# A change to a kernel

A Trainium2 kernel in raw Bass. Each change is traced through the code before it is run; then its result is given, and at the end why.

## The inputs

The reference program's inputs, by name, type and shape:

~~~text
x: float32 [1250, 1024]
src: int32 [20000]
dst: int32 [20000]
L0_gnn_W: float32 [1024, 1024]
L0_gnn_b: float32 [1024]
L0_mix_Wq: float32 [1024, 1024]
L0_mix_bq: float32 [1024]
L0_mix_Wk: float32 [1024, 1024]
L0_mix_bk: float32 [1024]
L0_mix_Wv: float32 [1024, 1024]
L0_mix_bv: float32 [1024]
L0_mix_Wo: float32 [1024, 1024]
L0_mix_bo: float32 [1024]
L0_mix_P: float32 [16, 64, 64]
L0_ffn_Wg: float32 [8, 1024, 128]
L0_ffn_Wu: float32 [8, 1024, 128]
L0_ffn_Wd: float32 [8, 128, 1024]
L0_ffn_Wr: float32 [1024, 8]
L0_ffn_temperature: float32 [1]
~~~

## The kernel

This version passes the check below. Parts that the changes do not touch are left out, as marked.

~~~python
from contextlib import ExitStack
import concourse.bass as bass
import numpy as np
from concourse import mybir
F32 = mybir.dt.float32
F32R = mybir.dt.float32r
F16 = mybir.dt.float16
I32 = mybir.dt.int32
ALU = mybir.AluOpType
ACT = mybir.ActivationFunctionType
AX_X = mybir.AxisListType.X
RMAX = bass.bass_isa.ReduceOp.max
P = 128
N = 1250
D = 1024
NT = (N + P - 1) // P
NP = NT * P
KC = D // P
W = D // 2
BANK = 512
HD = 64
E_EDGES = 20000
NCH = (E_EDGES + 4 * P - 1) // (4 * P) * 4
NEXP = 8
EPS = 1e-5
EXACT_COUNT = 4096
ZONE_LOW = -1.31100973754
ZONE_HIGH = 1.1e-7
LOGIT_MIN = -80.0
CENTER = 0.36787944117144233
WIN = 32
NWIN = NP // WIN
SRCG = NP // 4
NCHX = NCH + WIN
SHIFT = SRCG - WIN
RING = 12
# ... lines 37 to 44 stand in the diff
    done = 0
    for s in range(FIRST_WIN_STEP, last):
        goal = total * (s + 1 - FIRST_WIN_STEP) / (last - FIRST_WIN_STEP)
        steps[s] = []
        while w < NWIN and (done < goal - 2 or s == last - 1):
            steps[s].append(w)
            done += SHARE[w] + 1
            w += 1
    return steps
WINDOWS = _window_steps()
def _job_ids():
    names = []
    for hf in range(2):
        for t in range(NT):
            names.append(("v", hf, t))
            if 1 <= t <= KC:
                names.append(("fold", hf, t - 1))
        for t in range(NT):
            names.append(("k", hf, t))
            if hf == 1 and 1 <= t <= KC:
                names.append(("fold", 2, t - 1))
    for j in range(24):
        names.append(("q", j))
        names.append(("fold", 3, j) if j < KC else ("m", (j - KC) // 2, (j - KC) % 2))
    for hf in range(2):
        for t in range(NT):
            names.append(("h", hf, t))
    return {n: k for k, n in enumerate(names)}
JOB = _job_ids()
JOBS_DVE = {n: k for k, n in enumerate(n for n in JOB if n[0] != "q")}
JOB_NAMES = list(JOB)
OX = 16512
OXL = OX + 40960
OW0 = OXL + 40960
OW1 = OW0 + 32768
OH = OW1 + 32768
OS = OH + 40960
OC = OS + 21536
OY = OH + 30720
OP = OY + 20480
TOP = 229368
def gps_layer(nc, x, src, dst, wk_nat, wq_nat, pbd, bk_col, bq_col, wv_pan, bv, wh_pan, bh, wo_t, bo,
              wgu_pan, wd_pan, wr_t, temp, out):
    ctx = ExitStack()
    with ctx:
        def at(name, shape, dt, off):
            return nc.alloc_sbuf_tensor_at(name, shape, dt, offset=off)
        def sem(name):
            return ctx.enter_context(nc.semaphore(name))
        def dram(name, shape, dt=F32):
            return nc.dram_tensor(name, shape, dt, kind="Internal").ap()
        size = {F32: 4, F32R: 4, I32: 4, F16: 2}
        def lay_out(items, start, stop):
            tensors = []
            for name, shape, dt in items:
                tensors.append(at(name, shape, dt, start))
                start += (int(np.prod(shape[1:])) * size[dt] + 31) // 32 * 32
            assert start <= stop, (items[0][0], start - stop)
            return tensors
        qT_d = dram("qT_d", [2, KC, P, NP])
        m_d = dram("m_d", [2, 2, P, KC, W])
        c_d = dram("c_d", [NT, P, NP])
        x1_d = dram("x1_d", [NT, P, D])
        fb_d = dram("fb_d", [1, D])
        wx_d = dram("wx_d", [NEXP, NP])
        (ident, wr, wrs, zlog, wexp, dis, vscale, tmp_t, flag, degi, lnw, stats0, bqf, ones8) = lay_out((
            ("ident", [P, P], F32), ("wr", [P, KC * NEXP], F32), ("wrs", [P, KC, 2 * NEXP], F32R),
            ("zlog", [P, NT * NEXP], F32), ("wexp", [P, NT * NEXP], F32), ("dis", [P, NT], F32),
            ("vscale", [P, NT], F32), ("tmp_t", [P, 2], F32), ("flag", [P, 1], I32), ("degi", [P, 2], F32),
            ("lnw", [P, 2, 20], F32), ("stats0", [P, NT, 12], F32), ("bqf", [P, KC], F32),
            ("ones8", [2 * NEXP, NEXP], F32)), OC, TOP)
        xnH = at("xnH", [P, KC, NP], F32R, OX)
        xnL = at("xnL", [P, KC, NP], F32R, OXL)
        wH = [at(f"w{k}_hi", [P, KC, W], F32R, (OW0, OW1)[k]) for k in range(2)]
        wL = [at(f"w{k}_lo", [P, KC, W], F32R, (OW0, OW1)[k] + 16384) for k in range(2)]
        wR = [at(f"w{k}_raw", [P, KC, W], F32, (OW0, OW1)[k] + 16384) for k in range(2)]
        vst = at("vst", [P, NT, W], F32, OH)
        pbd_s = at("pbd_s", [P, KC, P], F32, OH + 20480)
        foldin = at("foldin", [P, 2, 4, P], F32, OH + 24576)
        kvF0 = at("kvF0", [P, 4, P], F32, OH + 28672)
        fbrow = at("fbrow", [1, D], F32, OH + 4 * 2048)
        srcI, dstI, d5I, d31I, d5F, d31F, srcF, srcG, dmin, cmin, cmax, cin, cx, row4 = lay_out((
            ("srcI", [P, NCH], I32), ("dstI", [P, NCH], I32), ("d5I", [P, NCH], I32), ("d31I", [P, NCH], I32),
            ("d5F", [P, NCH], F32), ("d31F", [P, NCH], F32), ("srcF", [P, NCH], F32), ("srcG", [P, NCH], F32),
            ("dmin", [P, NCH], F32), ("cmin", [P, 2], F32), ("cmax", [P, 2], F32), ("cin", [P, 2, NWIN], F32),
            ("cx", [P, 2, 2, NWIN], F32), ("row4", [1, 3, NWIN], F32)), OH + 6 * 2048, OH + 20480)
        xb = at("xb", [P, 3, D], F32, OY)
        xn = at("xn", [P, 2, D], F32, OY + 12288)
        hot1, hot2, cw, ktmp, rest1, rest2 = lay_out((
            ("hot1", [P, RING, P], F16), ("hot2", [P, RING, SRCG], F16), ("cw", [P, 3, SRCG], F32),
            ("ktmp", [P, 2, W], F32), ("rest1", [P, 2, P], F16), ("rest2", [P, 2, SRCG], F16)), OY, OP)
        (iota, iotaW, key1, key2, id16, idq, shifted, qmask, rowid, chunk, first2, share, rng, bvb, kbb, bkc, bqc,
         acc) = lay_out((
            ("iota", [P, SRCG], F16), ("iotaW", [P, NWIN], F32), ("key1", [P, NCHX], F32),
            ("key2", [P, NCHX], F32), ("id16", [P, P], F16), ("idq", [P, 4, P], F16),
            ("shifted", [P, SHIFT + 3 * WIN + SRCG], F16), ("qmask", [P, 4], F32), ("rowid", [P, NT], F32),
# ... lines 141 to 153 stand in the diff
        kvF1 = at("kvF1", [P, 4, P], F32, OH + 16384)
        dtmp = at("dtmp", [P, 4, NT], F32, OH + 18432)
        hH0 = at("hH0", [P, NT, W], F32R, OH)
        hL0 = at("hL0", [P, NT, W], F32R, OH + 20480)
        bhb = at("bhb", [P, D], F32, OS + 16896)
        htmp = at("htmp", [P, 2, W], F32, OS + 4096)
        qsetH = [at("qs0H", [P, KC, P], F32R, OS + 8192), at("qs1H", [P, KC, P], F32R, OXL + 20480),
                 at("qs2H", [P, KC, P], F32R, OW0 + 20480)]
        qsetL = [at("qs0L", [P, KC, P], F32R, OS + 12288), at("qs1L", [P, KC, P], F32R, OXL + 24576),
                 at("qs2L", [P, KC, P], F32R, OW0 + 24576)]
        xh = at("xh", [P, 3, W], F32, OXL + 28672)
        bob = [at("bob0", [P, W], F32, OXL + 34816), at("bob1", [P, W], F32, OW0 + 28672)]
        coff = [OX + 20480, OX + 30720, OW0, OW0 + 10240]
        cR = [at(f"cR{k}", [P, NT, P], F32, coff[k]) for k in range(4)]
        cL = [at(f"cL{k}", [P, NT, P], F32R, coff[k]) for k in range(4)]
        cH = [at(f"cH{k}", [P, NT, P], F32R, coff[k] + 5120) for k in range(4)]
        xz = at("xz", [P, D], F32, OS + 8192)
        xt = [at(f"xt{k}", [P, D], F32, OS + (0, 4096, 16384)[k]) for k in range(3)]
        x2H0 = at("x2H0", [P, 4, NP], F32R, OH)
        x2L0 = at("x2L0", [P, 4, NP], F32R, OH + 20480)
        zTs, route_t, route_s, wT = lay_out((
            ("zTs", [2 * NEXP, NP], F32), ("route_t", [P, 9, NT * NEXP], F32), ("route_s", [P, 2, NT], F32),
            ("wT", [NT * NEXP, P], F32)), OW0, OW0 + 10240)
        r_inh, r_dist, r_zone, r_w, r_fb, r_c, r_eq, r_rank, r_mask = (route_t[:, k, :] for k in range(9))
        r_s, r_none = (route_s[:, k, :] for k in range(2))
        guR = at("guR", [P, 2, 2, KC, P], F32, OW1)
        guL = at("guL", [P, 2, 2, KC, P], F32R, OW1)
# ... lines 181 to 189 stand in the diff
        d1R = at("d1R", [P, KC, W], F32, OH)
        d1L = at("d1L", [P, KC, W], F32R, OH)
        d1H = at("d1H", [P, KC, W], F32R, OH + 16384)
        ob = at("ob", [P, 4, W], F32, OX + 20480)
        def x2H(kc):
            return x2H0[:, kc, :] if kc < 4 else xnH[:, kc, :]
        def x2L(kc):
            return x2L0[:, kc, :] if kc < 4 else xnL[:, kc, :]
        def hT(e):
            if e < 4:
                return xnH[:, e, :], xnL[:, e, :]
            return (hTw[:, e - 4, 0, :], hTw[:, e - 4, 1, :]) if e < 7 else (hT7[:, 0, :], hT7[:, 1, :])
        ps = nc.alloc_psum_tensor("ps", [P, 8 * BANK], F32)
        def bank(b, n=BANK):
            return ps[:, b * BANK:b * BANK + n]
        def job_bank(name):
            return bank(2 + JOB[name] % 3)
        PAIR = ((0, 1), (5, 6), (2, 3), (4, 7))
        D_BANK = (0, 1, 5, 6, 2, 3, 4, 7)
        in_x = [sem(f"in_x{k}") for k in range(3)]
        in_w = [[sem(f"in_w{k}_{piece}") for piece in range(4)] for k in range(2)]
        in_const = sem("in_const")
        in_bias = sem("in_bias")
        in_edges = sem("in_edges")
        in_fold = [sem(f"in_fold{k}") for k in range(2)]
        in_bv = sem("in_bv")
        in_kb = sem("in_kb")
        fb_st = sem("fb_st")
        c_st = [sem(f"c_st{k}") for k in range(3)]
        q_st = [sem(f"q_st{k}") for k in range(3)]
        in_wo = [sem(f"in_wo{k}") for k in range(2)]
        m_st = [sem(f"m_st{k}") for k in range(2)]
        in_bh = sem("in_bh")
        in_m = [sem(f"in_m{k}") for k in range(2)]
        in_q = [sem(f"in_q{k}") for k in range(2)]
        in_c = [sem(f"in_c{k}") for k in range(2)]
        in_bo = sem("in_bo")
        in_xh = [sem(f"in_xh{k}") for k in range(3)]
        in_rest = [sem(f"in_rest{k}") for k in range(3)]
        in_sum = [sem(f"in_sum{k}") for k in range(3)]
        x1_st = [sem(f"x1_st{k}") for k in range(3)]
        wx_st = sem("wx_st")
        in_wb = [sem(f"in_wb{k}") for k in range(2)]
        in_gu = [[sem(f"in_gu{k}_{g}") for g in range(2)] for k in range(2)]
        in_d = [sem(f"in_d{k}") for k in range(6)]
        in_o = [sem(f"in_o{k}") for k in range(4)]
        o_st = [sem(f"o_st{k}") for k in range(4)]
        ident_ok = sem("ident_ok")
        consts = sem("consts")
# ... lines 239 to 260 left out
        acc_step = sem("acc_step")
# ... lines 262 to 311 left out
        pads = sem("pads")
# ... lines 313 to 330 left out
        def _(sp):
# ... lines 332 to 346 left out
            def store_window(w):
                t, k = w // 4, w % 4 * WIN
                sp.wait_ge(win_out, w + 1)
                sp.dma_start(c_d[t][k:k + WIN, :].rearrange("j (g c) -> g j c", g=4), cw[:, w % 3, :])\
                  .then_inc(c_st[w % 3], 16)
# ... lines 352 to 355 left out
            sp.dma_start(bvb[:], bv[:, 0:W].to_broadcast([P, W])).then_inc(in_bv, 16)
            sp.dma_start(wr[:], wr_t).then_inc(in_bias, 16)
            sp.dma_start(tmp_t[:, 0:1], temp.to_broadcast([P, 1])).then_inc(in_bias, 16)
# ... lines 359 to 363 left out
            sp.dma_start(kbb[:], fb_d[:, 0:W].to_broadcast([P, W])).then_inc(in_kb, 16)
# ... lines 365 to 371 left out
            sp.dma_start(bvb[:], bv[:, W:D].to_broadcast([P, W])).then_inc(in_bv, 16)
# ... lines 373 to 378 left out
            sp.dma_start(kbb[:], fb_d[:, W:D].to_broadcast([P, W])).then_inc(in_kb, 16)
# ... lines 380 to 399 left out
            def store_m(g, h):
                k = 2 * g + h
                sp.wait_ge(*drained(("m", g, h)))
                sp.dma_start(m_d[h, 0, :, g, :], mH[:, k % 2, :].bitcast(F32)).then_inc(m_st[k % 2], 16)
                sp.dma_start(m_d[h, 1, :, g, :], mL[:, k % 2, :].bitcast(F32)).then_inc(m_st[k % 2], 16)
            def store_q(j):
                m, c = j // 3, j % 3
                first, last = CHUNKS[c][0], CHUNKS[c][0] + QW[c]
                sp.wait_ge(q_lo, j + 1)
                sp.dma_start(qT_d[0, m, :, first:last], qH[c][:, 0:QW[c]].bitcast(F32)).then_inc(q_st[c], 16)
                sp.dma_start(qT_d[1, m, :, first:last], qL[c][:, 0:QW[c]].bitcast(F32)).then_inc(q_st[c], 16)
# ... lines 411 to 414 left out
            sp.dma_start(bhb[:], bh.to_broadcast([P, D])).then_inc(in_bh, 16)
# ... lines 416 to 452 left out
            for w in range(NWIN - 3, NWIN):
                sp.wait_ge(c_st[w % 3], 16 * (w // 3 + 1))
# ... lines 455 to 478 left out
            def load_gu(e):
                p = e % 2
                if e >= 2:
                    sp.wait_ge(up_mm, 3 * (e - 1))
                for g in range(2):
                    source = wgu_pan[e // 4, g].rearrange("q (k n) -> q k n", n=W)[:, :, e % 4 * P:(e % 4 + 1) * P]
                    sp.dma_start(guR[:, p, g], source).then_inc(in_gu[p][g], 16)
            sp.wait_ge(*made(("h", 1, NT - 1)))
            load_c(0)
            load_q(1)
            load_half(0)
            sp.dma_start(bob[0][:], bo[:, 0:W].to_broadcast([P, W])).then_inc(in_bo, 16)
            load_c(1)
            load_half(1)
            load_half(2)
            for i in range(2 * NT):
                t = i - NT
                if i + 2 < 2 * NT:
                    load_q(i + 2)
                if i == NT - 1:
                    sp.dma_start(bob[1][:], bo[:, W:D].to_broadcast([P, W])).then_inc(in_bo, 16)
                if 1 <= i <= NT:
                    store_half(i - 1)
                elif i > NT:
                    store_full(t - 1)
                if 1 <= i and i + 1 < 2 * NT:
                    load_c(i + 1)
                if 2 <= i < NT - 1:
                    load_half(i + 1)
                if 1 <= i <= 4:
                    load_m(1, i - 1)
                if i == 5:
                    sp.wait_ge(h_lo, 2 * NT)
                if 5 <= i < 8:
                    load_rest(i - 5)
                if i == NT:
                    load_sum(1)
                    load_sum(2)
                if i == NT + 1:
                    load_sum(0)
                if t >= 2 and t + 1 < NT:
                    load_rest(t + 1)
                    load_sum(t + 1)
                if i + 2 >= 2 * NT:
                    sp.wait_ge(g_done, 2 * NT)
                    load_gu(i + 2 - 2 * NT)
            store_full(NT - 1)
            def load_wb(n):
                e, c = n // 3, n % 3
# ... lines 528 to 534 stand in the diff
                sp.dma_start(d0R[k][:], wd_pan[0].rearrange("q (k n) -> q k n", n=W)[:, 4 * k:4 * k + 4, :])\
                  .then_inc(in_d[k], 16)
            sp.wait_ge(wT_out, 1)
            sp.dma_start(wx_d.rearrange("e (t n) -> t e n", t=NT), wT[:]).then_inc(wx_st, 16)
            sp.wait_ge(wx_st, 16)
            for n in range(24):
                if n == 23:
                    load_d0(0)
                load_wb(n)
                e = n // 3
                if n % 3 == 2 and e + 2 < NEXP:
                    load_gu(e + 2)
            def load_o(d):
                hf, t = d // NT, d % NT
                if d >= 4:
                    sp.wait_ge(o_st[d % 4], 16 * (d // 4))
                sp.dma_start(ob[:, d % 4, :], x1_d[t][:, hf * W:(hf + 1) * W]).then_inc(in_o[d % 4], 16)
            load_d0(1)
            for k in range(3):
                sp.wait_ge(x1_st[k], 16 * (8, 6, 6)[k])
            for d in range(4):
                load_o(d)
            for piece in range(4):
                cols = slice(2 * piece, 2 * piece + 2)
                sp.dma_start(d1R[:, cols, :], wd_pan[1].rearrange("q (k n) -> q k n", n=W)[:, cols, :]).then_inc(in_d[2 + piece], 16)
            for d in range(2 * NT):
                hf, t = d // NT, d % NT
                sp.wait_ge(d_dr, d + 1)
                sp.dma_start(out[t][:, hf * W:(hf + 1) * W], ob[:, d % 4, :]).then_inc(o_st[d % 4], 16)
                if d + 4 < 2 * NT:
                    load_o(d + 4)
            for k in range(4):
                sp.wait_ge(o_st[k], 16 * 5)
        @block.gpsimd
        def _(pool):
            for m in (ident, id16):
                pool.memset(m[:], 0.0).then_inc(ident_ok, 1)
            pool.wait_ge(ident_ok, 2)
            for m in (ident, id16):
                pool.affine_select(out=m[:], in_=m[:], compare_op=ALU.not_equal, fill=1.0, base=0,
                                   pattern=[[-1, P]], channel_multiplier=1).then_inc(ident_ok, 1)
            split = [0]
            def panel_lo(k, pieces=range(4)):
                for piece in pieces:
                    kcs = slice(2 * piece, 2 * piece + 2)
                    split[0] += 1
                    pool.wait_ge(pan_hi, split[0])
                    pool.tensor_tensor(wL[k][:, kcs, :], wR[k][:, kcs, :], wH[k][:, kcs, :].bitcast(F32),
                                       ALU.subtract).then_inc(pan_lo, 1)
            panel_lo(0)
            for m, value in ((idq, 0.0), (shifted, 0.0), (acc, 0.0), (qmask, 1.0), (key1, -1.0), (key2, -1.0),
                             (cmin, 1000.0), (cmax, -1.0), (kvF0, 0.0), (ones8, 0.0)):
                pool.memset(m[:], value).then_inc(consts, 1)
            pool.wait_ge(consts, 10)
            pool.wait_ge(ident_ok, 4)
            pool.affine_select(out=shifted[:], in_=shifted[:], compare_op=ALU.not_equal, fill=1.0, base=SHIFT,
                               pattern=[[-1, SHIFT + 3 * WIN + SRCG]], channel_multiplier=1).then_inc(consts, 1)
            pool.affine_select(out=qmask[:], in_=qmask[:], compare_op=ALU.is_ge, fill=0.0, base=0,
                               pattern=[[-WIN, 4]], channel_multiplier=1).then_inc(consts, 1)
            pool.wait_ge(consts, 12)
            pool.affine_select(out=qmask[:], in_=qmask[:], compare_op=ALU.is_ge, fill=0.0, base=WIN - 1,
                               pattern=[[WIN, 4]], channel_multiplier=-1).then_inc(consts, 1)
            pool.wait_ge(consts, 13)
            pool.tensor_tensor(idq[:], id16[:].unsqueeze(1).to_broadcast([P, 4, P]),
                               qmask[:].unsqueeze(2).to_broadcast([P, 4, P]), ALU.mult).then_inc(consts, 1)
            for m, pattern, base, channel in ((iota[:], [[1, SRCG]], 0, 0), (iotaW[:], [[1, NWIN]], 0, 0),
                                              (rowid[:], [[P, NT]], 0, 1), (chunk[:, :, 0], [[P, 2]], -1000, 1),
                                              (chunk[:, :, 1], [[P, 2]], 1, 1)):
                pool.iota(m, pattern, base=base, channel_multiplier=channel,
                          allow_small_or_imprecise_dtypes=True).then_inc(consts, 1)
            w = 0
            for n in sorted(set(SHARE), reverse=True):
                pool.memset(share[:, w:w + SHARE.count(n)], float(n)).then_inc(consts, 1)
                w += SHARE.count(n)
            for base in (0, -NEXP):
                pool.affine_select(out=ones8[:], in_=ones8[:], compare_op=ALU.not_equal, fill=1.0, base=base,
                                   pattern=[[-1, NEXP]], channel_multiplier=1).then_inc(wrs_ok, 1)
                pool.wait_ge(wrs_ok, 1 if base == 0 else 2)
            pool.wait_ge(in_bias, 32)
            wr3 = wr[:].rearrange("q (k e) -> q k e", e=NEXP)
            pool.tensor_copy(wrs[:, :, 0:NEXP], wr3).then_inc(wrs_ok, 1)
            pool.wait_ge(wrs_ok, 3)
            pool.tensor_tensor(wrs[:, :, NEXP:2 * NEXP], wr3, wrs[:, :, 0:NEXP].bitcast(F32), ALU.subtract)\
                .then_inc(wrs_ok, 1)
            panel_lo(0)
            for w in range(NWIN):
                if w:
                    pool.wait_ge(acc_step, w)
                pool.wait_ge(win_out, w + 1)
                pool.tensor_tensor(acc[:], acc[:], cw[:, w % 3, :], ALU.add).then_inc(acc_step, 1)
            def q_low(j):
                c, n = j % 3, CHUNKS[j % 3][1] - CHUNKS[j % 3][0]
                pool.wait_ge(q_hi, j + 1)
                pool.tensor_tensor(qL[c][:, 0:n], qF[c][:, 0:n], qH[c][:, 0:n].bitcast(F32), ALU.subtract)\
                    .then_inc(q_lo, 1)
            def wo_low(g):
                pool.wait_ge(wo_hi, g + 1)
                pool.tensor_tensor(woL[g % 2][:], woR[g % 2][:], woH[g % 2][:].bitcast(F32), ALU.subtract)\
                    .then_inc(wo_lo, 1)
# ... lines 634 to 641 stand in the diff
                if j == 2:
                    pool.wait_ge(pads, 3)
                q_low(j)
                if j >= KC and (j - KC) % 2 == 1 and (j - KC) // 2 + 2 < KC:
                    wo_low((j - KC) // 2 + 2)
                if j == 2:
                    pool.wait_ge(dg_max, 1)
                    pool.partition_all_reduce(degi[:, 1:2], degi[:, 0:1], P, RMAX).then_inc(dg_max, 1)
                if 14 <= j < 18:
                    panel_lo(0, (j - 14,))
            panel_lo(1)
            def add_bias(i):
                hf, t = i // NT, i % NT
                pool.wait_ge(in_bo, 16 * (hf + 1))
                if hf:
                    pool.wait_ge(in_rest[t % 3], 16 * (t // 3 + 1))
                    pool.tensor_tensor(xt[t % 3][:, W:D], xt[t % 3][:, W:D], bob[1][:], ALU.add).then_inc(x_in, 1)
                else:
                    pool.wait_ge(in_xh[t % 3], 16 * (t // 3 + 1))
                    pool.tensor_tensor(xh[:, t % 3, :], xh[:, t % 3, :], bob[0][:], ALU.add).then_inc(x_in, 1)
            def count_low(i):
                k = i // NT * 2 + i % 2
                pool.wait_ge(c_hi, i + 1)
                pool.tensor_tensor(cL[k][:], cR[k][:], cH[k][:].bitcast(F32), ALU.subtract).then_inc(c_lo, 1)
            add_bias(0)
            count_low(0)
            for i in range(2 * NT):
                if i + 1 < 2 * NT:
                    count_low(i + 1)
                    add_bias(i + 1)
            def gu_low(e):
                p = e % 2
                for g in range(2):
                    pool.wait_ge(gu_hi, 2 * e + g + 1)
                    pool.tensor_tensor(guL[:, p, g], guR[:, p, g], guH[:, p, g].bitcast(F32), ALU.subtract)\
                        .then_inc(gu_lo, 1)
            def hidden_low(n):
                e, c = n // 3, n % 3
                first, last = CHUNKS[c]
                pool.wait_ge(hT_hi, n + 1)
                hi, lo = hT(e)
                pool.tensor_tensor(lo[:, first:last], prd[:, n % 2, 0:last - first], hi[:, first:last].bitcast(F32),
                                   ALU.subtract).then_inc(hT_lo, 1)
            def down_low(k):
                lo, raw, hi = ((d0L[0], d0R[0], d0H[0]), (d0L[1], d0R[1], d0H[1]), (d1L, d1R, d1H))[k]
                for piece in range((2, 2, 4)[k]):
                    cols = slice(2 * piece, 2 * piece + 2)
                    pool.wait_ge(d_hi, 2 * k + piece + 1)
                    pool.tensor_tensor(lo[:, cols, :], raw[:, cols, :], hi[:, cols, :].bitcast(F32), ALU.subtract)\
# ... lines 691 to 693 left out
            for n in range(24):
                e, c = n // 3, n % 3
                if c == 0:
                    pool.wait_ge(a_done, 2 * NT)
                    hi, lo = hT(e)
                    for m in (hi, lo):
                        pool.memset(m[:, N:NP].bitcast(F32), 0.0).then_inc(pads, 1)
# ... lines 701 to 708 left out
        def _(act):
# ... lines 710 to 766 left out
            def window_out(w):
                act.wait_ge(win_mm, w + 1)
                if w >= 3:
                    act.wait_ge(c_st[w % 3], 16 * (w // 3))
                    act.wait_ge(acc_step, w - 2)
# ... lines 772 to 788 left out
            def q_feature(j):
                m, c, name = j // 3, j % 3, ("q", j)
                n = CHUNKS[c][1] - CHUNKS[c][0]
# ... lines 792 to 794 left out
                else:
                    act.wait_ge(hot_used, SEEN[NWIN])
                act.activation(qF[c][:, 0:n], job_bank(name)[:, 0:n], ACT.Relu, scale=1.0 / HD ** 0.5,
                               bias=bqf[:, m:m + 1]).then_inc(eq, 1)
                act.wait_ge(eq, j + 1)
                act.activation(qH[c][:, 0:n], qF[c][:, 0:n], ACT.Copy).then_inc(q_hi, 1)
# ... lines 801 to 805 left out
            def m_high(g, h):
# ... lines 807 to 810 left out
                act.activation(mH[:, k % 2, :], job_bank(name), ACT.Copy).then_inc(m_hi, 1)
            for j in range(24):
                if j == 0:
                    act.wait_ge(kvf, 2)
                    act.wait_ge(kv_done, 2 * NT)
                    act.wait_ge(acc_step, NWIN)
                    for w in range(NWIN - 3, NWIN):
                        act.wait_ge(c_st[w % 3], 16 * (w // 3 + 1))
                    act.activation(kvH[:, 0:4, :], kvF0[:], ACT.Copy).then_inc(kv_hi, 1)
                    act.wait_ge(kvf, 4)
                    act.activation(kvH[:, 4:8, :], kvF1[:], ACT.Copy).then_inc(kv_hi, 1)
# ... lines 822 to 896 left out
            def z_evac(k):
                first, last = ((0, 4), (4, 7), (7, 10))[k]
                act.wait_ge(z_mm, k + 1)
                act.wait_ge(a_done, 2 * NT)
                act.activation(zTs[:, first * P:last * P], bank((4, 7, 4)[k])[0:2 * NEXP, 0:(last - first) * P],
# ... lines 902 to 908 left out
            def gate(n):
                c = n % 3
                cols = CHUNKS[c][1] - CHUNKS[c][0]
# ... lines 912 to 914 left out
                act.activation(sil[:, n % 2, 0:cols], bank(PAIR[n % 4][0], cols), ACT.Silu).then_inc(silu_done, 1)
            def hidden_high(n):
                e, c = n // 3, n % 3
                first, last = CHUNKS[c]
                act.wait_ge(prod_step, 2 * n + 2)
                act.activation(hT(e)[0][:, first:last], prd[:, n % 2, 0:last - first], ACT.Copy).then_inc(hT_hi, 1)
# ... lines 921 to 940 left out
        def _(dve):
# ... lines 942 to 946 left out
            def refine(value, y, t, out_y, step, s):
                dve.tensor_tensor(t, y, y, ALU.mult).then_inc(step, 1)
                dve.wait_ge(step, s + 1)
                dve.tensor_tensor(t, t, value, ALU.mult).then_inc(step, 1)
                dve.wait_ge(step, s + 2)
                dve.tensor_scalar(t, t, -0.5, 1.5, ALU.mult, ALU.add).then_inc(step, 1)
                dve.wait_ge(step, s + 3)
                dve.tensor_tensor(out_y, y, t, ALU.mult).then_inc(step, 1)
                dve.wait_ge(step, s + 4)
            def refine_row(value, y, t, out_y, step, s):
                dve.tensor_scalar(t, y, y, value, ALU.mult, ALU.mult).then_inc(step, 1)
                dve.wait_ge(step, s + 1)
                dve.tensor_scalar(t, t, -0.5, 1.5, ALU.mult, ALU.add).then_inc(step, 1)
                dve.wait_ge(step, s + 2)
                dve.tensor_scalar(out_y, y, t, None, ALU.mult).then_inc(step, 1)
# ... lines 962 to 971 left out
            def ln1_finish(t):
# ... lines 973 to 979 left out
                dve.tensor_scalar(st[:, 19:20], st[:, 12:13], st[:, 18:19], -1.0, ALU.mult, ALU.mult)\
# ... lines 981 to 1008 left out
            def edges_convert():
# ... lines 1010 to 1013 left out
                edge(dve.tensor_scalar(dmin[:], d5F[:], 0.0, 1000.0, ALU.is_lt, ALU.mult))
                edge(dve.tensor_tensor(dmin[:], dmin[:], d5F[:], ALU.add))
                assert es[0] == EDGE_MIN
            def edges_keys():
# ... lines 1018 to 1020 left out
                edge(dve.tensor_scalar(vscale[:], rowid[:], float(N), 1.0 / HD ** 0.5, ALU.is_lt, ALU.mult))
# ... lines 1022 to 1025 left out
                edge(dve.scalar_tensor_tensor(out=key2[:, 0:NCH], in0=srcG[:], scalar=-float(SRCG), in1=srcF[:],
                                              op0=ALU.mult, op1=ALU.add))
                edge(dve.scalar_tensor_tensor(out=key1[:, 0:NCH], in0=srcG[:], scalar=float(WIN), in1=d31F[:],
                                              op0=ALU.mult, op1=ALU.add))
                edge(dve.scalar_tensor_tensor(out=key1[:, 0:NCH], in0=d5F[:], scalar=512.0, in1=key1[:, 0:NCH],
                                              op0=ALU.mult, op1=ALU.add))
# ... lines 1032 to 1036 left out
            def edges_inside(a):
                edge(dve.tensor_scalar(cin[:, a, :], iotaW[:], cmin[:, a:a + 1], None, ALU.is_ge))
                edge(dve.scalar_tensor_tensor(out=cin[:, a, :], in0=iotaW[:], scalar=cmax[:, a:a + 1],
                                              in1=cin[:, a, :], op0=ALU.is_le, op1=ALU.mult))
                for j in range(2):
                    edge(dve.tensor_scalar(cx[:, a, j, :], cin[:, a, :], chunk[:, a, j:j + 1], None, ALU.mult))
            def edges_ends():
                dve.wait_ge(range_mm, 2)
                edge(dve.tensor_reduce(first2[:, 0:1], bank(7)[0:NWIN, 0:2 * P], AX_X, ALU.min))
                edge(dve.tensor_reduce(first2[:, 1:2], bank(7)[0:NWIN, 2 * P:4 * P], AX_X, ALU.max))
                assert es[0] == EDGE_PAIR
            def edges_row():
                dve.wait_ge(range_mm, 3)
                edge(dve.tensor_scalar(row4[:, 0, :], bank(5)[0:1, 0:NWIN], 1000.0, float(NCH - 1), ALU.add, ALU.min))
                edge(dve.tensor_tensor(row4[:, 2, :], row4[:, 0, :], share[:], ALU.add))
                edge(dve.scalar_tensor_tensor(out=row4[:, 1, :], in0=row4[:, 2, :], scalar=1.0,
                                              in1=bank(5)[0:1, NWIN:2 * NWIN], op0=ALU.add, op1=ALU.max))
# ... lines 1054 to 1083 left out
            def one_hots(w):
                first = dve.value_load(rng[0:1, 0, w:w + 1], min_val=0, max_val=NCH - 1)
                stop = dve.value_load(rng[0:1, 1, w:w + 1], min_val=2, max_val=NCHX - 1)
                for n in range(SEEN[w], SEEN[w + 1]):
                    if n >= RING:
                        dve.wait_ge(hot_used, n - RING + 1)
                    hot_pair(hot1[:, n % RING, :], hot2[:, n % RING, :], w, bass.ds(first + (n - SEEN[w]), 1), hot_ready)
                p = w % 2
                with dve.Fori(first + SHARE[w], stop) as j:
# ... lines 1093 to 1096 left out
            def kv_out(hf):
                target = (kvF0, kvF1)[hf]
                dve.wait_ge(kv_done, (hf + 1) * NT)
                if hf:
                    dve.wait_ge(pads, 1)
# ... lines 1102 to 1120 left out
            def m_low(g, h):
# ... lines 1122 to 1125 left out
                dve.tensor_tensor(mL[:, k % 2, :], job_bank(name), mH[:, k % 2, :].bitcast(F32), ALU.subtract)\
                   .then_inc(ev, 1)
            kv_out(1)
            for j in range(24):
# ... lines 1130 to 1133 left out
                if j == 0:
                    for hf in range(2):
                        own = slice(4 * hf, 4 * hf + 4)
                        dve.wait_ge(kv_hi, hf + 1)
                        dve.tensor_tensor(kvL[:, own, :], (kvF0, kvF1)[hf][:], kvH[:, own, :].bitcast(F32), ALU.subtract)\
# ... lines 1139 to 1157 left out
            def h_low(hf, t):
# ... lines 1159 to 1165 left out
                dve.scalar_tensor_tensor(out=low, in0=source, scalar=dis[:, t:t + 1], in1=high.bitcast(F32),
                                         op0=ALU.mult, op1=ALU.subtract).then_inc(h_lo, 1)
# ... lines 1168 to 1180 left out
            def add_sums(i):
                dve.wait_ge(g_dr, i + 1)
                dve.wait_ge(a_done, i + 1)
                dve.scalar_tensor_tensor(out=mix_target(i), in0=bank(5 + i % 2), scalar=dis[:, i % NT:i % NT + 1],
                                         in1=mix_target(i), op0=ALU.mult, op1=ALU.add).then_inc(a_dr, 1)
# ... lines 1186 to 1189 left out
            def ln2(t):
# ... lines 1191 to 1201 left out
                dve.tensor_scalar(st[:, 19:20], st[:, 12:13], st[:, 18:19], -1.0, ALU.mult, ALU.mult).then_inc(x1s, 1)
# ... lines 1203 to 1230 left out
            def spread(m):
                return m.unsqueeze(2).to_broadcast([P, NT, NEXP])
# ... lines 1233 to 1236 left out
            dve.tensor_scalar(zlog[:], bank(7, NT * NEXP), tmp_t[:, 1:2], None, ALU.mult).then_inc(z_step, 1)
            dve.wait_ge(z_step, 2)
            route(dve.tensor_scalar(r_c, zlog[:], LOGIT_MIN, None, ALU.max))
            dve.wait_ge(rt_act, 1)
            route(dve.tensor_scalar(r_inh, r_inh, 1.0, None, ALU.add))
            route(dve.reciprocal(r_inh, r_inh))
            route(dve.tensor_scalar(r_dist, r_inh, CENTER, None, ALU.subtract))
            route(dve.tensor_scalar(r_c, r_inh, -1.0, CENTER, ALU.mult, ALU.add))
            route(dve.tensor_tensor(r_dist, r_dist, r_c, ALU.max))
            route(dve.tensor_scalar(r_zone, zlog[:], ZONE_HIGH, None, ALU.is_le))
            route(dve.scalar_tensor_tensor(out=r_zone, in0=zlog[:], scalar=ZONE_LOW, in1=r_zone, op0=ALU.is_ge,
                                           op1=ALU.mult))
            dve.wait_ge(rt_act, 2)
            route(dve.tensor_tensor(r_w, r_w, r_zone, ALU.mult))
            route(dve.tensor_reduce(r_s, by_tile(r_w), AX_X, ALU.add))
            route(dve.tensor_scalar(r_none, r_s, 1e-8, None, ALU.is_lt))
            dve.wait_ge(rt_act, 3)
            route(dve.tensor_copy(r_c, r_fb))
            for e in range(NEXP):
                route(dve.memset(by_tile(r_rank)[:, :, e], float(NEXP - e)))
            for k in range(2):
                route(dve.tensor_reduce(r_s, by_tile(r_c), AX_X, ALU.max))
                route(dve.tensor_tensor(by_tile(r_eq), by_tile(r_c), spread(r_s), ALU.is_equal))
                route(dve.tensor_tensor(r_eq, r_eq, r_rank, ALU.mult))
                route(dve.tensor_reduce(r_s, by_tile(r_eq), AX_X, ALU.max))
                route(dve.tensor_tensor(by_tile(r_eq), by_tile(r_eq), spread(r_s), ALU.is_equal))
                if k == 0:
                    route(dve.tensor_copy(r_mask, r_eq))
                    route(dve.scalar_tensor_tensor(out=r_c, in0=r_eq, scalar=-2.0, in1=r_c, op0=ALU.mult,
                                                   op1=ALU.add))
            route(dve.tensor_tensor(r_mask, r_mask, r_eq, ALU.add))
            route(dve.tensor_tensor(r_fb, r_fb, r_mask, ALU.mult))
            def normalise(m):
                route(dve.tensor_reduce(r_s, by_tile(m), AX_X, ALU.add))
                route(dve.tensor_scalar(r_s, r_s, 1e-8, None, ALU.max))
                route(dve.reciprocal(r_s, r_s))
                route(dve.tensor_tensor(by_tile(m), by_tile(m), spread(r_s), ALU.mult))
            normalise(r_fb)
            route(dve.tensor_tensor(by_tile(r_fb), by_tile(r_fb), spread(r_none), ALU.mult))
            route(dve.tensor_scalar(r_none, r_none, -1.0, 1.0, ALU.mult, ALU.add))
            route(dve.tensor_tensor(by_tile(r_w), by_tile(r_w), spread(r_none), ALU.mult))
            route(dve.tensor_tensor(r_w, r_w, r_fb, ALU.add))
            normalise(r_w)
            route(dve.tensor_copy(wexp[:], r_w))
            assert rs[0] == ROUTE_STEPS
            def product(n):
                c = n % 3
                cols = CHUNKS[c][1] - CHUNKS[c][0]
                dve.wait_ge(in_wb[n % 2], 16 * (n // 2 + 1))
# ... lines 1286 to 1292 stand in the diff
                dve.tensor_tensor(prd[:, n % 2, 0:cols], prd[:, n % 2, 0:cols], sil[:, n % 2, 0:cols], ALU.mult)\
                   .then_inc(prod_step, 1)
            for n in range(24):
                product(n)
            for d in range(2 * NT):
                dve.wait_ge(in_o[d % 4], 16 * (d // 4 + 1))
                dve.wait_ge(d_mm, d + 1)
                dve.tensor_tensor(ob[:, d % 4, :], bank(D_BANK[d % 8]), ob[:, d % 4, :], ALU.add).then_inc(d_dr, 1)
        @block.tensor
        def _(pe):
            for p in range(2):
                pe.sem_inc(rest_used[p], 1)
            pe.wait_ge(ident_ok, 4)
            def transposes(t):
                pe.wait_ge(xn_done, t + 1)
                for h in range(2):
                    if t:
                        pe.wait_ge(xl_done, 2 * (t - 1) + h + 1)
                    for k in range(4):
                        kc = 4 * h + k
                        mm = pe.transpose(bank(h)[:, k * P:(k + 1) * P], xn[:, t % 2, kc * P:(kc + 1) * P], ident[:])
                    mm.then_inc(t1_done, 1)
            def free_bank(name):
                if JOB[name] >= 3:
                    pe.wait_ge(*drained(JOB_NAMES[JOB[name] - 3]))
            def rows(name, t, w, ready=None):
                free_bank(name)
                target, cols = job_bank(name), slice(t * P, (t + 1) * P)
                for kc in range(KC):
                    if ready is not None and kc % 2 == 0:
                        pe.wait_ge(pan_lo, ready + kc // 2 + 1)
                    pe.matmul(target, xnH[:, kc, cols], wH[w][:, kc, :], start=(kc == 0), stop=False)
                    pe.matmul(target, xnH[:, kc, cols], wL[w][:, kc, :], start=False, stop=False)
                    mm = pe.matmul(target, xnL[:, kc, cols], wH[w][:, kc, :], start=False, stop=(kc == KC - 1))
                mm.then_inc(mm_done, 1)
            def fold(f, kc):
                name, n = ("fold", f, kc), fold_index(f, kc)
                free_bank(name)
                pe.wait_ge(in_fold[n % 2], 16 * (n // 2 + 1))
                for g in range(4):
                    mm = pe.matmul(job_bank(name)[:, g * P:(g + 1) * P], foldin[:, n % 2, g, :],
                                   pbd_s[:, f % 2 * 4 + g, :], start=True, stop=True)
                mm.then_inc(mm_done, 1)
            def folded_biases():
                pe.wait_ge(in_const, 48)
                for c in range(KC):
                    pe.matmul(bank(6 + c // 4)[0:1, c % 4 * P:(c % 4 + 1) * P], bkc[:, c:c + 1], pbd_s[:, c, :],
                              start=True, stop=True)
                for c in range(KC):
# ... lines 1342 to 1350 left out
            def window_chunks():
                pe.wait_ge(edge_step, EDGE_IN)
                for j in range(2):
                    for a in range(2):
                        col = (2 * j + a) * P
                        mm = pe.transpose(bank(7)[0:NWIN, col:col + P], cx[:, a, j, :], ident[:])
                mm.then_inc(range_mm, 1)
            def range_row():
                pe.wait_ge(edge_step, EDGE_PAIR)
                for j in range(2):
                    mm = pe.matmul(bank(5)[0:1, j * NWIN:(j + 1) * NWIN], first2[:, j:j + 1], ident[0:NWIN, 0:NWIN],
# ... lines 1362 to 1378 left out
            def window(w):
# ... lines 1380 to 1389 left out
                first = pe.value_load(rng[0:1, 0, w:w + 1], min_val=0, max_val=NCH - 1)
                stop = pe.value_load(rng[0:1, 1, w:w + 1], min_val=2, max_val=NCHX - 1)
                with pe.Fori(first + SHARE[w], stop):
# ... lines 1393 to 1426 left out
            def columns(name, m, c, w):
                free_bank(name)
                first, last = CHUNKS[c]
                target, block_cols = job_bank(name)[:, 0:last - first], slice(m % 4 * P, (m % 4 + 1) * P)
                for kc in range(KC):
                    pe.matmul(target, wH[w][:, kc, block_cols], xnH[:, kc, first:last], start=(kc == 0), stop=False)
                    pe.matmul(target, wH[w][:, kc, block_cols], xnL[:, kc, first:last], start=False, stop=False)
                    mm = pe.matmul(target, wL[w][:, kc, block_cols], xnH[:, kc, first:last], start=False,
                                   stop=(kc == KC - 1))
                mm.then_inc(mm_done, 1)
            def mixed(g, h):
# ... lines 1438 to 1442 left out
                pe.matmul(job_bank(name), kvH[:, g, :], woH[g % 2][:, cols], start=True, stop=False)
                pe.matmul(job_bank(name), kvH[:, g, :], woL[g % 2][:, cols], start=False, stop=False)
                pe.matmul(job_bank(name), kvL[:, g, :], woH[g % 2][:, cols], start=False, stop=True)\
                  .then_inc(mm_done, 1)
            def degrees():
                pe.wait_ge(acc_step, NWIN)
# ... lines 1449 to 1515 left out
            def router(k):
                first, last = ((0, 4), (4, 7), (7, 10))[k]
                cols, n = slice(first * P, last * P), (last - first) * P
                target = bank((4, 7, 4)[k])
                pe.wait_ge(x2l, 2 * last)
# ... lines 1521 to 1545 left out
            def expert(n, g):
                e, c = n // 3, n % 3
                p, (first, last) = e % 2, CHUNKS[c]
                target = bank(PAIR[n % 4][g], last - first)
# ... lines 1550 to 1554 left out
                for kc in range(KC):
                    high, low = guH[:, p, g, kc, :], guL[:, p, g, kc, :]
                    pe.matmul(target, high, x2H(kc)[:, first:last], start=(kc == 0), stop=False)
                    pe.matmul(target, high, x2L(kc)[:, first:last], start=False, stop=False)
                    mm = pe.matmul(target, low, x2H(kc)[:, first:last], start=False, stop=(kc == KC - 1))
# ... lines 1560 to 1577 left out
            def down(d, first, last):
                hf, t = d // NT, d % NT
                target, cols = bank(D_BANK[d % 8]), slice(t * P, (t + 1) * P)
                if first == 0:
# ... lines 1582 to 1586 left out
                for e in range(first, last):
# ... lines 1588 to 1602 left out
                if last == KC:
                    mm.then_inc(d_mm, 1)
            pe.wait_ge(pads, 3 + 2 * NEXP)
# ... lines 1606 to 1648 left out
~~~

## The check

Each version is built for the chip and then run in the instruction-level simulator with its race detector on. The run must end, and the outputs must be finite and agree with the reference within bounds. A version can fail by a data race, a semaphore race, a deadlock, NaN or inf, wrong values, a read of memory that it has not written, or a refusal by the build. The simulator fills memory that was never written with NaN and refuses most reads of bytes that still belong to an earlier tile.

## Change 1, to the kernel above

~~~diff
--- before.py
+++ after.py
@@ -37,8 +37,8 @@
 SHARE = [25, 11, 8, 7, 6, 6, 5, 5, 5, 5] + [4] * 7 + [3] * 22 + [1]
 SEEN = [sum(SHARE[:w]) for w in range(NWIN + 1)]
 FIRST_WIN_STEP = NT + 1
-CHUNKS = ((0, 418), (418, 834), (834, 1250))
-QW = (418, 416, 446)
+CHUNKS = ((0, 512), (512, 1024), (1024, 1250))
+QW = (512, 512, 256)
 def _window_steps():
     steps, w, last = {}, 0, 4 * NT
     total = SEEN[NWIN] + NWIN
@@ -141,13 +141,13 @@
             ("chunk", [P, 2, 2], F32), ("first2", [NWIN, 2], F32), ("share", [1, NWIN], F32),
             ("rng", [1, 2, NWIN], I32), ("bvb", [P, W], F32), ("kbb", [P, W], F32), ("bkc", [P, KC], F32),
             ("bqc", [P, KC], F32), ("acc", [P, SRCG], F32)), OP, OC)
-        qF = [at(f"qF{c}", [P, QW[2]], F32, OY + 3584 * c) for c in range(3)]
-        qL = [at(f"qL{c}", [P, QW[2]], F32R, OY + 3584 * c) for c in range(3)]
-        qH = [at(f"qH{c}", [P, QW[2]], F32R, OY + 3584 * c + 1792) for c in range(3)]
-        kvH = at("kvH", [P, KC, P], F32R, OY + 10752)
-        kvL = at("kvL", [P, KC, P], F32R, OY + 14848)
-        mH = at("mH", [P, 2, W], F32R, OY + 18944)
-        mL = at("mL", [P, 2, W], F32R, OY + 23040)
+        qF = [at(f"qF{c}", [P, QW[c]], F32, OY + 4096 * c) for c in range(3)]
+        qL = [at(f"qL{c}", [P, QW[c]], F32R, OY + 4096 * c) for c in range(3)]
+        qH = [at(f"qH{c}", [P, QW[c]], F32R, OY + 4096 * c + 2048) for c in range(3)]
+        kvH = at("kvH", [P, KC, P], F32R, OY + 12288)
+        kvL = at("kvL", [P, KC, P], F32R, OY + 16384)
+        mH = at("mH", [P, 2, W], F32R, OY + 20480)
+        mL = at("mL", [P, 2, W], F32R, OY + 24576)
         woR = [at(f"woR{p}", [P, D], F32, OH + 8192 * p) for p in range(2)]
         woL = [at(f"woL{p}", [P, D], F32R, OH + 8192 * p) for p in range(2)]
         woH = [at(f"woH{p}", [P, D], F32R, OH + 8192 * p + 4096) for p in range(2)]
@@ -181,9 +181,9 @@
         guH = at("guH", [P, 2, 2, KC, P], F32R, OW1 + 16384)
         hTw = at("hTw", [P, 3, 2, NP], F32R, OW0)
         hT7 = at("hT7", [P, 2, NP], F32R, OS)
-        wB = at("wB", [P, 2, 418], F32, OS + 10240)
-        sil = at("sil", [P, 2, 418], F32, OS + 10240 + 3360)
-        prd = at("prd", [P, 2, 418], F32, OS + 10240 + 6720)
+        sil = at("sil", [P, 2, W], F32, OS + 10240)
+        prd = at("prd", [P, 2, W], F32, OS + 14336)
+        wB = [at("wB0", [P, W], F32, OS + 18432), at("wB1", [P, W], F32, OW0 + 30720)]
         d0R = [at(f"d0R{k}", [P, 4, W], F32, OW1 + 8192 * k) for k in range(2)]
         d0L = [at(f"d0L{k}", [P, 4, W], F32R, OW1 + 8192 * k) for k in range(2)]
         d0H = [at(f"d0H{k}", [P, 4, W], F32R, OW1 + 16384 + 8192 * k) for k in range(2)]
@@ -528,7 +528,7 @@
                 if n >= 2:
                     sp.wait_ge(prod_step, 2 * (n - 2) + 1)
                 first, last = CHUNKS[c]
-                sp.dma_start(wB[:, n % 2, 0:last - first], wx_d[e:e + 1, first:last].to_broadcast([P, last - first]))\
+                sp.dma_start(wB[n % 2][:, 0:last - first], wx_d[e:e + 1, first:last].to_broadcast([P, last - first]))\
                   .then_inc(in_wb[n % 2], 16)
             def load_d0(k):
                 sp.wait_ge(up_mm, 3 * (NEXP - 1 + k))
@@ -634,8 +634,11 @@
             pool.wait_ge(kv_done, 2 * NT)
             pool.memset(kvF1[:], 0.0).then_inc(pads, 1)
             pool.wait_ge(hot_used, SEEN[NWIN])
-            pool.memset(qL[2][:, 416:QW[2]].bitcast(F32), 0.0).then_inc(pads, 1)
-            pool.memset(qH[2][:, 416:QW[2]].bitcast(F32), 0.0).then_inc(pads, 1)
+            pool.wait_ge(acc_step, NWIN)
+            for w in range(NWIN - 3, NWIN):
+                pool.wait_ge(c_st[w % 3], 16 * (w // 3 + 1))
+            pool.memset(qL[2][:, CHUNKS[2][1] - CHUNKS[2][0]:QW[2]].bitcast(F32), 0.0).then_inc(pads, 1)
+            pool.memset(qH[2][:, CHUNKS[2][1] - CHUNKS[2][0]:QW[2]].bitcast(F32), 0.0).then_inc(pads, 1)
             for j in range(24):
                 if j < 2:
                     wo_low(j)
@@ -1286,7 +1289,7 @@
                 dve.wait_ge(up_mm, n + 1)
                 if n >= 2:
                     dve.wait_ge(hT_lo, n - 1)
-                dve.tensor_tensor(prd[:, n % 2, 0:cols], bank(PAIR[n % 4][1], cols), wB[:, n % 2, 0:cols], ALU.mult)\
+                dve.tensor_tensor(prd[:, n % 2, 0:cols], bank(PAIR[n % 4][1], cols), wB[n % 2][:, 0:cols], ALU.mult)\
                    .then_inc(prod_step, 1)
                 dve.wait_ge(silu_done, n + 1)
                 dve.wait_ge(prod_step, 2 * n + 1)
~~~

### Trace

1. The diff, hunk by hunk.
 - `CHUNKS`/`QW`: column pieces become 512, 512, 226, with stores of 512, 512, 256.
 - `qF/qL/qH/kvH/kvL/mH/mL`: stride 4096; every later buffer moves up and `mL` ends at `OY + 28672`.
 - `wB`, `sil`, `prd`: `sil` and `prd` widen and move; `wB` splits into `wB0` at `OS + 18432` and `wB1` at `OW0 + 30720`.
 - `load_wb`: takes the list form `wB[n % 2]`.
 - Pool: new waits on `acc_step` and `c_st` before the two pad memsets, whose bounds follow `CHUNKS`.
 - `product`: reads `wB[n % 2]`.

2. Base addresses. OX=16512, OXL=57472, OW0=98432, OW1=131200, OH=163968, OS=204928, OC=226464, OY=194688, OP=215168. So OS = OY+10240 and OP = OY+20480. The constants NP=1280, SRCG=320, NCH=160, NCHX=192 and NWIN=40 follow from the printed formulas.

3. Chunk widths. A 512-column fp32 output fills one 2 KiB bank, the limit the Trainium skill's PSUM page gives for one matmul, and the moving operand stays at 512. Stores cover 0–512, 512–1024 and 1024+256=1280=NP, so `qT_d` is written in full. `qF[c][:, 0:n]` has n at most `QW[c]`. This closes.

4. Do the q sets now meet `cw`? In the OY area `hot1` takes 0–3072, `hot2` 3072–10752, `cw` 10752–14592, `ktmp` 14592–18688, `rest1` to 19200 and `rest2` to 20480. `qH[2]` is now 10240–11264, so it enters `cw[0]`; the pad memset hits 11144–11264. Pool now waits `acc_step` 40 (its own reads) and `c_st` for w=37, 38, 39 (208, 208, 224), which covers the stores. ACT has the same waits at `j == 0`, before `q_feature`. The pads are not input to the window stores, so the new waits form no printed cycle. This closes on `pool.wait_ge(c_st[w % 3], 16 * (w // 3 + 1))`.

5. `kvH` 12288–16384 and `kvL` 16384–20480 cover `cw`, `ktmp`, `rest1` and `rest2`. The ACT writes follow `kv_done` 2·NT, `acc_step` 40 and `c_st`. DVE writes `kvL` only after `dve.wait_ge(kv_hi, hf + 1)`, which carries the end of every window. Closed.

6. `mH` is OP+0 to OP+4096 and `mL` OP+4096 to OP+8192. The constants start at OP: `iota` 0, `iotaW` 640, `key1` 800, `key2` 1568, `id16` 2336, `idq` 2592, `shifted` 3616, `qmask` 5024, `rowid` 5056, `chunk` 5120, `first2` 5152, `share` 5184, `rng` 5344, `bvb` 5664–7712, `kbb` 7712–9760, `bkc`, `bqc`, and `acc` 9824–11104. The old `mL` ended at OP+6656, the new one reaches `kbb`. Value and key jobs are over by `kv_done` 2·NT, which `kv_out(1)` waits for before any `m_low`, so `kbb` is dead by then.

7. Other names cover those addresses too. `bhb` is `at("bhb", [P, D], F32, OS + 16896)`: bytes 221824–225920, which is OP+6656 to OP+10752. The old `mL` ended at OY+27136 = 221824, exactly where `bhb` begins. The new `mL` ends at OY+28672 = 223360 = OS+18432. `mL[:, 1, :]` is OS+16384 to OS+18432, so 1536 bytes per partition, `bhb[:, 0:384]`, are shared. `bhb` did not move in the diff.

8. Are these two uses ordered?
 - Writers of `mL[1]`: `dve.tensor_tensor(mL[:, k % 2, :], job_bank(name), mH...)` for odd k = 1, 3, …, 15.
 - Reader: `sp.dma_start(m_d[h, 1, :, g, :], mL[:, k % 2, :]...)`, ending on `m_st[1]`.
 - Other writer: `sp.dma_start(bhb[:], bh.to_broadcast([P, D])).then_inc(in_bh, 16)`, which stands shortly after the `store_m` and `store_q` definitions, for the h jobs that follow every m job.

 The four lines between the definitions and this load, and the lines after it, are left out, so two placements need testing.

9. Placement one: the load precedes the m stores. The old layout allowed that, since `bhb` covers only `kbb`, `bkc`, `bqc`, the top of `bvb` and most of `acc`, which are finished after the degrees. Then DVE writes `mL[1]` at k=1 into `bhb[:, 0:384]`, and the diff adds no `in_bh` wait to `m_low`. The printed lines show no order for the accesses; if the DMA lands first, the bias is overwritten, and h takes wrong values.

10. Placement two: the load follows the m stores. The last, `store_m(7, 1)`, reads `mL[1]` by DMA, and the load then writes the same bytes by another DMA on the same issuer. The DMA page of the Trainium skill says nothing orders DMAs across the 16 engines and that the ordering a kernel author has is the completion semaphore. An `m_st[1]` wait of the full count before the load would give that order. The old layout had no overlap to call for one, and the diff adds none.

11. The up-projection buffers. `hT7` is OS+0–10240, `sil` 10240–14336, `prd` 14336–18432, `wB0` 18432–20480, all within 21536. `hTw` takes 3·2·1280·4 = 30720 bytes, so `wB1` starts exactly at its end and stops at OW1. The bytes of `wB1` belonged to `wL[0]`, whose last reads are over by `sp.wait_ge(g_done, 2 * NT)`. `load_wb` for n of 2 or more waits `prod_step` 2(n-2)+1, after the read of that slot.

12. Does `wB0` hit a pending read? It equals `xt2[:, W:D]`. The body of `store_full` is left out; if `store_full(8)` reads those bytes, the printed wait on `x1_st` comes only after the `load_wb` loop. The old `prd` touched the same bytes through DVE, so some unseen ordering may exist; whether it reaches `load_wb(0)` is undecided. This stays a secondary doubt.

13. Weighing. The collision of `mL[1]` with `bhb` is an arithmetic fact of the layout and is met first, in the m phase or at the h bias load. Under either placement the diff adds no wait for the overlap; an unseen `m_st` wait ahead of the load would rescue it. The race detector is the likely reporter, with wrong values the alternative where the bias is simply overwritten. The `wB0` doubt comes later. The forecast is a data race over `mL` and `bhb`.

Verdict before the run: it fails with a data race (chance of passing: 6 in 100).

### Result

The version read memory that it had not written, or went out of bounds.

~~~text
RuntimeError: Attempt to read data for sbuf tensor bhb_139 (id: 96) accessed memory that's potentially conflicting with
  - mL_128 (line 91, 
~~~

## Trying a fix

Step 7 found it: `bhb_139` is `bhb`, `mL_128` is `mL`, sharing the 1536 bytes computed there; the message is cut after `line 91`. Repair needs disjoint bytes: packing `qH[2]` at its 1024-byte width frees them. Step 12's `wB0` doubt gets the `x1_st[2]` wait.

~~~diff
--- before.py
+++ after.py
@@ -144,9 +144,9 @@
         qF = [at(f"qF{c}", [P, QW[c]], F32, OY + 4096 * c) for c in range(3)]
         qL = [at(f"qL{c}", [P, QW[c]], F32R, OY + 4096 * c) for c in range(3)]
-        qH = [at(f"qH{c}", [P, QW[c]], F32R, OY + 4096 * c + 2048) for c in range(3)]
-        kvH = at("kvH", [P, KC, P], F32R, OY + 12288)
-        kvL = at("kvL", [P, KC, P], F32R, OY + 16384)
-        mH = at("mH", [P, 2, W], F32R, OY + 20480)
-        mL = at("mL", [P, 2, W], F32R, OY + 24576)
+        qH = [at(f"qH{c}", [P, QW[c]], F32R, OY + 4096 * c + 4 * QW[c]) for c in range(3)]
+        kvH = at("kvH", [P, KC, P], F32R, OY + 10752)
+        kvL = at("kvL", [P, KC, P], F32R, OY + 14848)
+        mH = at("mH", [P, 2, W], F32R, OY + 18944)
+        mL = at("mL", [P, 2, W], F32R, OY + 23040)
         woR = [at(f"woR{p}", [P, D], F32, OH + 8192 * p) for p in range(2)]
         woL = [at(f"woL{p}", [P, D], F32R, OH + 8192 * p) for p in range(2)]
@@ -538,4 +538,5 @@
             sp.dma_start(wx_d.rearrange("e (t n) -> t e n", t=NT), wT[:]).then_inc(wx_st, 16)
             sp.wait_ge(wx_st, 16)
+            sp.wait_ge(x1_st[2], 16 * 6)
             for n in range(24):
                 if n == 23:
~~~

The q sets end at `OY + 10240`, below `kvH` at `OY + 10752`, and `mL` ends at `OY + 27136`, where `bhb` begins. The four lower buffers regain offsets that passed. The added wait asks for the 96 that the printed later loop already expects, from stores issued before it, so it should not deadlock. What remains is the expert phase, which the failing run may never have reached, with its moved `sil`, `prd` and `wB`. Chance of passing: 80 in 100.

The patched version passed the check.

The run confirms that the repacked version passes; it was not run on a chip. Separate bytes cure the overlap and keep the wide chunks. They were not strictly needed, as the try had it: a bias load issued only after the last `mL[1]` store has completed, by a wait for its full `m_st[1]` count, would also leave `bhb` as the last writer; that was not run. The `x1_st[2]` wait, tested by no run alone, rests on the left-out `store_full`, as does the forecast's "from stores issued before it"; it may order `load_wb(0)` more than needed. As `qH[2]` now ends below `cw`, Pool's added `acc_step` and `c_st` waits before the pad memsets could go.

## Why change 1 failed

The rule that decides the case is the check's own: most reads of bytes that still belong to another tensor are refused. Before the change only the placement protected `bhb`: `mL` stopped where it began, so no order between their writers was needed. The likely order is that the bias load lands, a later odd `m_low` writes, and the h work then reads `bhb`. On a chip the same order, not run there, would feed part of `mL` into h as bias, since the bytes are shared by address.

The trace in hindsight. Steps 7 and 9 reached the cause. Step 13 went wrong in choosing the report. It wrote "The race detector is the likely reporter, with wrong values the alternative", and step 9 ended in wrong values, without testing that order against the check's printed sentence that the simulator "refuses most reads of bytes that still belong to an earlier tile". `bhb` and `mL` are separately named tensors, so a read of `bhb` after `mL` wrote its bytes meets that refusal before any value is compared. The message reports a read of `bhb`, an access that the list in step 8 leaves out.

Step 10's order, load after the last `mL` store, would leave `bhb` as the last writer; it does not fit the message well. The doubt of step 12 over `wB0` is not settled: the patched version adds a wait there, and its pass does not show whether that wait was needed.

To carry over. When a tensor placed at a hand-chosen offset is moved or enlarged, compare its new byte range, both ends, with the range of every other name there. If two names share bytes, ask who wrote last before each read: where another name did, this check refuses most such reads instead of reporting wrong values.
